# A change to a kernel

A Trainium2 kernel in Tile for eight cores. Each change is traced through the code before it is run; then its result is given, and at the end why.

## The inputs

From the reference program:

~~~python
kernel_name = 'mk_conv_seq_d2_conv_nhwc256_95fdbd'
~~~

The reference program's inputs, by name, type and shape, before any split over the cores:

~~~text
x: bfloat16 [4, 64, 256, 256]
L0_conv_z: bfloat16 [1, 256, 33]
L0_conv_Xw1: bfloat16 [33, 64]
L0_conv_Xb1: bfloat16 [64]
L0_conv_Xw2: bfloat16 [64, 64]
L0_conv_Xb2: bfloat16 [64]
L0_conv_Xw3: bfloat16 [64, 64]
L0_conv_Xb3: bfloat16 [64]
L0_conv_Xwo: bfloat16 [64, 64]
L0_conv_Xfreq: bfloat16 [1, 64]
L0_conv_Yw1: bfloat16 [33, 64]
L0_conv_Yb1: bfloat16 [64]
L0_conv_Yw2: bfloat16 [64, 64]
L0_conv_Yb2: bfloat16 [64]
L0_conv_Yw3: bfloat16 [64, 64]
L0_conv_Yb3: bfloat16 [64]
L0_conv_Ywo: bfloat16 [64, 64]
L0_conv_Yfreq: bfloat16 [1, 64]
L0_conv_bias: bfloat16 [64]
~~~

## The kernel

This version passes the check below.

~~~python
import math
import numpy as np
import ml_dtypes
import concourse.bass as bass
from concourse import mybir
from concourse.libnrt import PhysicalAddress, get_dma_mask_from_physical, logical_to_physical_core_id
BF = mybir.dt.bfloat16
F32 = mybir.dt.float32
ALU = mybir.AluOpType
ACT = mybir.ActivationFunctionType
POOL = mybir.EngineType.Pool
B, C, H, W = 4, 64, 256, 256
NCH = 8
NSAMP = -(-B * H * W // 9)
OFF = [4 * b % 9 for b in range(B)]
PW = 1160
IX = 136
MAGIC = 12582912.0
ROWS = 4096
def input_shard_spec():
    ax = ("core_a", "core_b", "hbm")
    return {
        "L0_conv_Xwo": (None, ax),
        "L0_conv_Ywo": (None, ax),
    }
def _decay_table():
    t = np.linspace(0.0, 1.0, 256).astype(np.float32)
    deltas = np.linspace(math.log(0.01) / 1.5, math.log(0.01) / 0.3, 64).astype(np.float32)
    d = np.exp(-t[None, :] * np.abs(deltas)[:, None]).astype(np.float32)
    tab = np.zeros((8, 16, 256), np.float32)
    for r in range(8):
        tab[r, 0:8] = d[8 * r:8 * r + 8] / 512.0
        tab[r, 8:16] = d[8 * r:8 * r + 8]
    return tab.reshape(128, 256)
def rev(ap, start, n):
    return bass.AP(ap.tensor, ap.offset + start, [list(ap.ap[0]), [-1, n]])
def kernel(tc, ins, outs):
    nc = tc.nc
    out = outs[0]
    x = ins["x"]
    L = lambda n: ins["L0_conv_" + n]
    dec_d = nc.inline_tensor(_decay_table(), name="decay_tab")
    idb_d = nc.inline_tensor(np.eye(128, dtype=np.float32).astype(ml_dtypes.bfloat16), name="ident_b")
    idf_np = np.zeros((128, 4, 64), np.float32)
    idf_np[0:64, 0] = idf_np[64:128, 0] = np.eye(64)
    idf_np[0:64, 1] = idf_np[0:64, 2] = 1.5 * np.eye(64)
    idf_np[0:64, 3] = 0.01 * np.eye(64)
    idf_d = nc.inline_tensor(idf_np.reshape(128, 256), name="ident_f")
    pid = nc.sync.partition_id()
    keep = tc.sbuf_pool(name="keep", bufs=1)
    keepp = keep.__enter__()
    X = [keepp.tile([128, ROWS], BF, name=f"X{b}") for b in range(B)]
    O = X
    Xr = {b: keepp.tile([128, ROWS], BF, name=f"Xr{b}") for b in range(1, B)}
    early = [keepp.tile([128, ROWS], BF, name=f"early{k}") for k in range(3)]
    Y = [keepp.tile([128, NCH, 2, 256], BF, name=f"Y{k}") for k in range(2)]
    xs = [keepp.tile([128, NCH, 2, 256], BF, name=f"xs{b}") for b in range(B)]
    BD = keepp.tile([128, 128], BF, name="BD")
    BR = keepp.tile([128, 128], BF, name="BR")
    nb = keepp.tile([128, 1], F32, name="nb")
    flag = keepp.tile([1, 8], F32, name="flag")
    flags = [keepp.tile([1, 8, 8], F32, name=f"flags{k}") for k in range(4)]
    psA = tc.psum_pool(name="psA", bufs=2)
    psa = psA.__enter__()
    convc = tc.sbuf_pool(name="conv", bufs=1)
    cp = convc.__enter__()
    A = [cp.tile([128, 2, PW], BF, name=f"A{c}") for c in range(NCH)]
    TX = [cp.tile([128, 256], BF, name=f"TX{c}") for c in range(NCH)]
    TY = [cp.tile([128, 424], BF, name=f"TY{c}") for c in range(NCH)]
    XS = cp.tile([128, 9, NCH, 32], BF, name="XS")
    Cs = cp.tile([128, 8, NCH, 36], BF, name="Cs")
    Z = cp.tile([128, 9, NCH, 36], BF, name="Z")
    idx = cp.tile([128, 432], BF, name="idx")
    idb = idx[:, IX:IX + 128]
    bcol = cp.tile([128, 1], BF, name="bcol")
    bcolf = cp.tile([128, 1], F32, name="bcolf")
    idf = cp.tile([128, 4, 64], F32, name="idf")
    ones1 = cp.tile([1, 128], BF, name="ones1")
    biasb = cp.tile([1, 8], BF, name="biasb")
    biasc = cp.tile([128, 8], F32, name="biasc")
    hrev = cp.tile([16, 512], BF, name="hrev")
    G = cp.tile([128, 65], F32, name="G")
    Gall = cp.tile([128, 8, 65], F32, name="Gall")
    ones64 = cp.tile([64, 128], F32, name="ones64")
    wz = cp.tile([128, 256], BF, name="wz")
    warm = cp.tile([1, 8], F32, name="warm")
    mlpc = tc.sbuf_pool(name="mlpc", bufs=1)
    mc = mlpc.__enter__()
    z_sb = mc.tile([128, 2, 34], BF, name="z_sb")
    zT = mc.tile([34, 256], F32, name="zT")
    W1b = mc.tile([34, 128], BF, name="W1b")
    W1 = mc.tile([34, 128], F32, name="W1")
    W23b = mc.tile([128, 2, 64], BF, name="W23b")
    WOb = mc.tile([128, 8], BF, name="WOb")
    W2 = mc.tile([128, 128], F32, name="W2")
    W3 = mc.tile([128, 128], F32, name="W3")
    WO = mc.tile([128, 16], F32, name="WO")
    brow = mc.tile([1, 2, 128], BF, name="brow")
    browf = mc.tile([1, 2, 128], F32, name="browf")
    ones1f = mc.tile([1, 256], F32, name="ones1f")
    frow = mc.tile([1, 128], BF, name="frow")
    fqB = mc.tile([128, 128], F32, name="fqB")
    dec = mc.tile([16, 256], F32, name="dec")
    sched = tc.manual_schedule()
    sched.__enter__()
    sy, sc, gp = nc.sync, nc.scalar, nc.gpsimd
    zd = L("z") if len(L("z").shape) == 2 else L("z")[0]
    def load_x(b, h):
        src = x[b, bass.ds(pid * NCH + 4 * h, 4)].rearrange("c (k p) w -> p (c k) w", p=128)
        sy.dma_start(out=xs[b][:, 4 * h:4 * h + 4], in_=src)
    def load_rows(b):
        for q in range(2):
            src = x[b, :, bass.ds(pid * 16 + 128 * q, 16), :].rearrange("c r w -> c (r w)")
            sy.dma_start(out=Xr[b][64 * q:64 * q + 64, :], in_=src)
    nc.vector.memset(z_sb[:, :, 33], 1.0)
    nc.vector.memset(wz[:], 0.0)
    nc.vector.memset(ones1[:], 1.0)
    def keep_warm(n):
        t = psa.tile([128, 256], F32, name="wt", tag="m")
        for _ in range(n):
            nc.tensor.matmul(t[:], wz[:, 0:128], wz[:], start=True, stop=True)
    nc.vector.memset(ones1f[:], 1.0)
    gp.memset(flag[:], 0.0)
    sy.dma_start(out=z_sb[:, :, 0:33], in_=zd.rearrange("(a p) e -> p a e", p=128))
    for k, n in enumerate("XY"):
        gp.dma_start(out=frow[0:1, 64 * k:64 * k + 64], in_=L(n + "freq")[:, :])
        sc.dma_start(out=W1b[0:33, 64 * k:64 * k + 64], in_=L(n + "w1")[:, :])
        sc.dma_start(out=W1b[33:34, 64 * k:64 * k + 64], in_=L(n + "b1")[None, :])
    nc.scalar.activation(warm[:], ones1[0:1, 0:8], ACT.Sin)
    sy.dma_start(out=idb, in_=idb_d[:, :])
    for l in range(1, 3):
        for k, n in enumerate("XY"):
            gp.dma_start(out=brow[0:1, l - 1, 64 * k:64 * k + 64], in_=L(f"{n}b{l + 1}")[None, :])
    for k, n in enumerate("XY"):
        sy.dma_start(out=W23b[64 * k:64 * k + 64, 0, :], in_=L(n + "w2")[:, :])
    load_x(0, 0)
    for k, n in enumerate("XY"):
        sy.dma_start(out=W23b[64 * k:64 * k + 64, 1, :], in_=L(n + "w3")[:, :])
    load_x(1, 0)
    for k, n in enumerate("XY"):
        sy.dma_start(out=WOb[64 * k:64 * k + 64, :], in_=L(n + "wo")[:, :])
    sy.dma_start(out=dec[:], in_=dec_d[bass.ds(pid * 16, 16), :])
    sy.dma_start(out=biasb[:], in_=L("bias")[bass.ds(pid * NCH, NCH)][None, :])
    load_x(2, 0)
    load_x(3, 0)
    nc.vector.memset(W2[:], 0.0)
    nc.vector.memset(W3[:], 0.0)
    nc.vector.memset(WO[:], 0.0)
    gp.memset(idx[:, 0:IX], 0.0)
    gp.memset(idx[:, IX + 128:432], 0.0)
    gp.memset(hrev[:, 256:512], 0.0)
    gp.memset(XS[:, :, :, 29:32], 0.0)
    gp.memset(XS[:, 4:9, :, 0], 0.0)
    for c in range(NCH):
        gp.memset(TY[c][:, 0:8], 0.0)
        gp.memset(TY[c][:, 264:424], 0.0)
        for k in range(2):
            a = A[c][:, k, :]
            gp.memset(bass.AP(a.tensor, a.offset + 256, [list(a.ap[0]), [288, 4], [1, 40]]), 0.0)
    gp.memset(Z[:, 8, :, :], 1.0)
    gp.memset(ones64[:], 1.0)
    gp.memset(BD[:], 0.0)
    gp.memset(BR[:], 0.0)
    if True:
        mp = mc
        pz = psa.tile([34, 256], BF, name="pz", tag="m")
        for a in range(2):
            nc.tensor.transpose(pz[:, 128 * a:128 * a + 128], z_sb[:, a, :], idb)
        nc.vector.tensor_copy(zT[:], pz[:])
        pf = psa.tile([128, 128], F32, name="pf", tag="c")
        nc.tensor.matmul(pf[:], ones1[:], frow[:], start=True, stop=True)
        nc.vector.tensor_scalar(fqB[:], pf[:], 1.0 / (2.0 * math.pi), None, ALU.mult)
        nc.vector.tensor_tensor(W1[:], W1b[:], fqB[0:34, :], ALU.mult)
        pms = [psa.tile([128, 256], F32, name="pm", tag=t) for t in ("s1", "s2", "c")]
        fb = fqB[0:1, :]
        fv = bass.AP(fb.tensor, fb.offset, [list(fb.ap[0]), [0, 2], [1, 128]])
        nc.vector.tensor_tensor(browf[:], brow[:], fv, ALU.mult)
        def widen(l):
            for k in range(2):
                p = slice(64 * k, 64 * k + 64)
                if l < 2:
                    nc.vector.tensor_tensor((W2, W3)[l][p, p], W23b[p, l, :], fqB[p, p], ALU.mult)
                else:
                    nc.vector.tensor_copy(WO[p, 8 * k:8 * k + 8], WOb[p, :])
        hprev = [zT[:, 0:128], zT[:, 128:256]]
        for l, Wl in enumerate((W1, W2, W3)):
            hn = []
            for f in range(2):
                nc.tensor.matmul(pms[l][:, 128 * f:128 * f + 128], Wl[:], hprev[f], start=(l == 0), stop=(l == 0 or f == 1))
            for f in range(2):
                pm = pms[l][:, 128 * f:128 * f + 128]
                t = mp.tile([128, 128], F32, name="t", tag=f"t{f}")
                nf = mp.tile([128, 128], F32, name="nf", tag=f"nf{f}")
                h = mp.tile([128, 128], F32, name="h", tag=f"h{f}")
                nc.vector.tensor_scalar(t[:], pm, MAGIC, None, ALU.add)
                nc.vector.scalar_tensor_tensor(nf[:], t[:], MAGIC, pm, ALU.subtract, ALU.subtract)
                nc.scalar.activation(h[:], nf[:], ACT.Sin, scale=-6.283185)
                hn.append(h[:])
            if l == 2:
                keep_warm(6)
            if l < 2:
                nc.tensor.matmul(pms[l + 1][:], browf[0:1, l, :], ones1f[:], start=True, stop=False)
            hprev = hn
            widen(l)
        po = psa.tile([16, 256], F32, name="po", tag="m")
        for f in range(2):
            nc.tensor.matmul(po[:, 128 * f:128 * f + 128], WO[:], hprev[f], start=True, stop=True)
        nc.vector.tensor_tensor(rev(hrev[:, :], 255, 256), po[:], dec[:], ALU.mult)
    mlpc.__exit__(None, None, None)
    def strip_src(row):
        s = hrev[row:row + 1, :]
        return bass.AP(s.tensor, s.offset, [list(s.ap[0]), [1, 128], [1, 256]])
    def strips(c):
        sy.dma_start(out=TX[c][:], in_=strip_src(c))
        gp.dma_start(out=TY[c][:, 8:264], in_=strip_src(8 + c))
    load_x(0, 1)
    strips(0)
    strips(1)
    for c in range(2, 5):
        load_x(c - 1, 1)
        strips(c)
    for c in range(5, NCH):
        strips(c)
    sy.dma_start(out=bcol[0:64, :], in_=L("bias")[:, None])
    sy.dma_start(out=bcol[64:128, :], in_=L("bias")[:, None])
    for b in range(1, B):
        load_rows(b)
    sy.dma_start(out=idf[:], in_=idf_d[:, :].rearrange("p (a s) -> p a s", a=4))
    pb = psa.tile([128, 8], F32, name="pb", tag="m")
    nc.tensor.matmul(pb[:], ones1[:], biasb[:], start=True, stop=True)
    nc.vector.tensor_copy(biasc[:], pb[:])
    gp.tensor_copy(bcolf[:], bcol[:])
    def sampled_x(h):
        for t in range(3):
            px = psa.tile([128, 3, 4, 32], F32, name="px", tag="c")
            for u in range(3):
                s = 3 * t + u
                i0 = 0 if s < 4 else 1
                for hc in range(2):
                    for b in range(B):
                        j = IX + (2 * s) % 9 - OFF[b] - 128 * hc
                        xv = xs[b][:, 4 * h, hc, :]
                        src = bass.AP(xv.tensor, xv.offset + s + 252 - 9 * i0, [list(xv.ap[0]), [512, 4], [-9, 29 - i0]])
                        nc.tensor.matmul(px[32 * b:32 * b + 32, u, :, i0:29], idx[:, j:j + 280:9], src, start=(hc == 0), stop=(hc == 1))
            bb = biasc[:, 4 * h:4 * h + 4]
            for s0, s1, i0 in ((3 * t, min(3 * t + 3, 4), 0), (max(3 * t, 4), 3 * t + 3, 1)):
                if s1 <= s0:
                    continue
                bv = bass.AP(bb.tensor, bb.offset, [list(bb.ap[0]), [0, s1 - s0], [1, 4], [0, 29 - i0]])
                nc.vector.tensor_tensor(XS[:, s0:s1, 4 * h:4 * h + 4, i0:29], px[:, s0 - 3 * t:s1 - 3 * t, :, i0:29], bv, ALU.mult)
    def stage1(c, b):
        p1 = psa.tile([128, 2, 256], F32, name="p1", tag=("s1", "s2")[b % 2])
        for wc in range(2):
            nc.tensor.matmul(p1[:, wc, :], xs[b][:, c, 0, 128 * wc:128 * wc + 128], rev(TX[c][:, :], 255, 256), start=True, stop=False)
            nc.tensor.matmul(p1[:, wc, 128:256], xs[b][:, c, 1, 128 * wc:128 * wc + 128], rev(TX[c][:, :], 255, 128), start=False, stop=True)
        o = 288 * b + OFF[b]
        if b % 2:
            nc.vector.tensor_copy(A[c][:, :, o:o + 256], p1[:])
        else:
            nc.scalar.copy(A[c][:, :, o:o + 256], p1[:])
    def sampled(c):
        pc = psa.tile([128, 8, 36], F32, name="pc", tag="c")
        for t in range(3):
            n = (16, 4)[t == 2]
            for k in range(3):
                for g in range(4):
                    s, m0 = (8, 32 * g) if t == 2 else (4 * t + g, 0)
                    r = (2 * s) % 9
                    if k < 2:
                        j = 8 + 3 - s + 128 * k
                        lhs = TY[c][:, j:j + 280:9]
                        av = A[c][:, k, :]
                        src = bass.AP(av.tensor, av.offset + r + 9 * m0, [list(av.ap[0]), [9 * n, 8], [9, n]])
                    else:
                        lhs = XS[:, s, c, :]
                        src = idx[:, IX + m0:IX + m0 + 8 * n].rearrange("p (d j) -> p d j", d=8)
                    nc.tensor.matmul(pc[32 * g:32 * g + 32, :, 16 * t:16 * t + n], lhs, src, start=(k == 0), stop=(k == 2))
        if c % 2:
            nc.vector.tensor_copy(Cs[:, :, c, :], pc[:])
        else:
            nc.scalar.copy(Cs[:, :, c, :], pc[:])
    sampled_x(0)
    keep_warm(6)
    for c in range(NCH):
        for b in range(B):
            stage1(c, b)
        if c == 3:
            sampled_x(1)
        if c % 2 == 0 and c > 0:
            sampled(c - 2)
            sampled(c - 1)
    sampled(NCH - 2)
    sampled(NCH - 1)
    nc.scalar.activation(warm[:], ones1[0:1, 0:8], ACT.Sqrt)
    todo = {b: list(range(NCH)) for b in range(B)}
    def image(b, act):
        c = todo[b].pop(0)
        count[0] += 1
        p2 = psa.tile([128, 2, 256], F32, name="p2", tag=("s1", "s2")[count[0] % 2])
        o = 288 * b + OFF[b]
        for e in range(2):
            nc.tensor.matmul(p2[:, e, :], A[c][:, 0, o + 128 * e:o + 128 * e + 128], rev(TY[c][:, :], 8 + 255, 256), start=True, stop=False)
            nc.tensor.matmul(p2[:, e, 128:256], A[c][:, 1, o + 128 * e:o + 128 * e + 128], rev(TY[c][:, :], 8 + 255, 128), start=False, stop=True)
        y = Y[b % 2][:, c]
        if b == 0:
            nc.vector.scalar_tensor_tensor(y, xs[b][:, c], biasc[:, c:c + 1], p2[:], ALU.mult, ALU.add)
        else:
            (nc.scalar.copy if act else nc.vector.tensor_copy)(y, p2[:])
    count = [0]
    def on_dve():
        image(0, False)
    def on_act():
        image(1, True)
    def apply(b):
        for k in range(8):
            pa = psa.tile([128, 512], F32, name="pa", tag=("s1", "s2")[k % 2])
            f = slice(512 * k, 512 * k + 512)
            if b >= 1:
                nc.tensor.matmul(pa[:], BR[:], Xr[b][:, f], start=True, stop=False)
            nc.tensor.matmul(pa[:], BD[:], X[b][:, f], start=(b == 0), stop=True)
            o = O[b][:, 512 * k:512 * k + 512]
            if k % 2 == 0:
                nc.scalar.activation(o, pa[:], ACT.Identity, bias=nb[:])
            else:
                nc.vector.tensor_scalar(o, pa[:], nb[:], None, ALU.add)
    ov = out.rearrange("b c h w -> b c (h w)")
    issued = []
    def store_piece(r, b, tile, f0, f1):
        dst = ov[b].rearrange("c (q f) -> q c f", q=2)[:, :, r * ROWS + f0:r * ROWS + f1]
        i = sy.dma_start(out=dst, in_=tile[:, f0:f1])
        if len(issued) >= 12:
            tc.add_manual_dep(i.ins, issued[-2].ins.name, mybir.DependencyInfo(mybir.DependencyClass.Sync, mybir.DependencyReason.DATA), reason="queue depth")
        issued.append(i)
    def store(b, n=2):
        for h in range(n):
            store_piece(0, b, O[b], ROWS // n * h, ROWS // n * (h + 1))
    np_c = tc.sbuf_pool(name="nsp", bufs=1)
    npl = np_c.__enter__()
    with tc.collective(replica_groups=[list(range(8))], shared_outs=[Z[:], Gall[:], X[0][:], X[1][:]], sems=48) as cc:
        inc = cc.remote_dma_broadcast_einops(Z[:, 0:8], Cs[:], remote_sem=cc.sems[0], rearrange="R p S c j -> S p R c j")
        cc.wait_inc(cc.sems[0], inc, acquire=[Z[:]])
        def send_bulk(h, b, sem):
            i = 0
            for e in range(2):
                i += h.remote_dma_broadcast_einops(X[b][64 * e:64 * e + 64, :], Y[b % 2][:, :, e, :], remote_sem=sem, rearrange="R (S r) c w -> S (R c) (r w)")
            h.wait_inc(sem, i, acquire=[X[b][:]])
        for _ in range(4):
            on_dve()
            on_act()
        pg = psa.tile([128, 72], F32, name="pg", tag="c")
        for j in range(36):
            nc.tensor.matmul(pg[64 * (j % 2):64 * (j % 2) + 64, :], Z[:, 0:8, :, j].rearrange("p r c -> p (r c)"), Z[:, 0:9, :, j].rearrange("p r c -> p (r c)"), start=(j < 2), stop=(j >= 34))
        nc.scalar.copy(G[:], pg[:, 0:65])
        inc = cc.remote_dma_broadcast_einops(Gall[:], G[:], remote_sem=cc.sems[1], repeat="R p f -> S p R f")
        cc.wait_inc(cc.sems[1], inc, acquire=[Gall[:]])
        for _ in range(4):
            on_act()
            on_dve()
        gr = npl.tile([128, 65], F32, name="gr", tag="gr")
        nc.vector.tensor_reduce(gr[:], Gall[:].rearrange("p r f -> p f r"), mybir.AxisListType.X, ALU.add)
        I64, I15, I15x2, I001 = idf[0:64, 0, :], idf[0:64, 1, :], idf[0:64, 1:3, :].rearrange("p a f -> p (a f)"), idf[0:64, 3, :]
        for b in range(2):
            send_bulk(cc, b, cc.sems[2 + b])
        def small(name, shape):
            return npl.tile(shape, F32, name=name, tag=name)
        def product(name, P, R, n=64):
            t = psa.tile([64, n], F32, name=name, tag="m")
            nc.tensor.matmul(t[:], I15, R, start=True, stop=False)
            nc.tensor.matmul(t[:], P, R, start=False, stop=True)
            return t
        pgs = psa.tile([64, 65], F32, name="pgs", tag="m")
        nc.tensor.matmul(pgs[:], idf[:, 0, :], gr[:], start=True, stop=True)
        keep_warm(2)
        cov = small("cov", [64, 64])
        nc.vector.scalar_tensor_tensor(cov[:], pgs[:, 0:64], 1.0 / NSAMP, I001, ALU.mult, ALU.add)
        Zc = small("Zc0", [64, 65])
        nc.scalar.mul(Zc[:, 64:65], pgs[:, 64:65], 1.0 / NSAMP)
        nc.scalar.copy(Zc[:, 0:64], I64)
        sq = small("sq", [64, 64])
        rss = small("rss", [64, 1])
        nc.vector.scalar_tensor_tensor(sq[:], cov[:], 1.0, cov[:], ALU.mult, ALU.mult, accum_out=rss[:])
        pc2 = psa.tile([64, 64], F32, name="pc2", tag="m")
        nc.tensor.matmul(pc2[:], cov[:], cov[:], start=True, stop=True)
        pn = psa.tile([128, 1], F32, name="pn", tag="c")
        nc.tensor.matmul(pn[:], ones64[:], rss[:], start=True, stop=True)
        keep_warm(2)
        ch = small("ch", [64, 64])
        nc.vector.tensor_scalar(ch[:], cov[:], -1.125, None, ALU.mult)
        nrm = small("nrm", [128, 2])
        inv = small("inv", [128, 2])
        C2 = small("C2", [64, 64])
        C2s = small("C2s", [64, 64])
        C3s = small("C3s", [64, 64])
        nc.scalar.copy(C2[:], pc2[:])
        nc.scalar.activation(nrm[:, 0:1], pn[:], ACT.Sqrt)
        pc3 = psa.tile([64, 64], F32, name="pc3", tag="m")
        nc.tensor.matmul(pc3[:], cov[:], C2[:], start=True, stop=True)
        keep_warm(4)
        nc.vector.tensor_scalar(C2s[:], C2[:], 0.75, None, ALU.mult)
        nc.vector.reciprocal(inv[:, 0:1], nrm[:, 0:1])
        nc.scalar.mul(C3s[:], pc3[:], -0.125)
        a = inv[0:64, 0:1]
        nc.vector.scalar_tensor_tensor(C3s[:], C3s[:], a, C2s[:], ALU.mult, ALU.add)
        nc.vector.scalar_tensor_tensor(C3s[:], C3s[:], a, ch[:], ALU.mult, ALU.add)
        P = small("P1", [64, 64])
        nc.vector.tensor_scalar(P[:], C3s[:], a, None, ALU.mult)
        T = small("T1", [64, 64])
        nc.vector.tensor_tensor(T[:], P[:], I15, ALU.add)
        P0 = small("P0", [64, 64])
        nc.vector.tensor_scalar(P0[:], cov[:], a, -0.5, ALU.mult, ALU.mult)
        nc.scalar.activation(nrm[:, 1:2], nrm[:, 0:1], ACT.Sqrt)
        for it in range(1, 4):
            pS = product("pS", P[:], P[:])
            S = small(f"S{it}", [64, 64])
            nc.scalar.copy(S[:], pS[:])
            if it == 1:
                pz0 = product("pz0", P0[:], Zc[:], 65)
                Zc = small("Zc1", [64, 65])
                nc.vector.tensor_copy(Zc[:], pz0[:])
                nc.vector.reciprocal(inv[:, 1:2], nrm[:, 1:2])
                ib = small("ib", [128, 1])
                ninv = small("ninv", [128, 1])
                nc.vector.tensor_tensor(ib[:], inv[:, 1:2], bcolf[:], ALU.mult)
                nc.vector.tensor_scalar(ninv[:], inv[:, 1:2], -1.0, None, ALU.mult)
            keep_warm(2)
            pP = psa.tile([64, 64], F32, name="pP", tag="m")
            nc.tensor.matmul(pP[:], T[:], S[:], start=True, stop=True)
            Pn = small(f"P{it + 1}", [64, 64])
            nc.scalar.copy(Pn[:], pP[:])
            pZ = psa.tile([64, 65], F32, name="pZ", tag="m")
            nc.tensor.matmul(pZ[:], T[:], Zc[:], start=True, stop=True)
            keep_warm(2)
            T = small(f"T{it + 1}", [64, 64])
            nc.vector.tensor_tensor(T[:], Pn[:], I15, ALU.add)
            Zc = small(f"Zc{it + 1}", [64, 65])
            nc.vector.tensor_copy(Zc[:], pZ[:])
            P = Pn
        halves = []
        for h in range(2):
            p = slice(64 * h, 64 * h + 64)
            pD = psa.tile([128, 65], F32, name="pD", tag="m")
            nc.tensor.matmul(pD[p, :], T[:], Zc[:], start=True, stop=True)
            halves.append((p, pD))
        (p, q), (pD, qD) = [[h[i] for h in halves] for i in range(2)]
        keep_warm(4)
        nc.vector.tensor_scalar(BD[p, p], pD[p, 0:64], inv[p, 1:2], None, ALU.mult)
        nc.scalar.mul(BD[q, q], qD[q, 0:64], inv[q, 1:2])
        nc.vector.tensor_scalar(nb[p, :], pD[p, 64:65], inv[p, 1:2], -1.0, ALU.mult, ALU.mult)
        nc.scalar.mul(nb[q, :], qD[q, 64:65], ninv[q, :])
        nc.vector.tensor_scalar(BR[p, p], pD[p, 0:64], ib[p, :], None, ALU.mult)
        nc.scalar.mul(BR[q, q], qD[q, 0:64], ib[q, :])
    groups = [list(range(8))]
    def gather(k, moves, bulk=(), stream=None):
        tiles = [t for _, _, t in moves]
        n = len(tiles)
        with tc.collective(replica_groups=groups, shared_outs=tiles + [X[b][:] for b in bulk] + [flags[k][:]], sems=n + 2 + len(bulk), stream=stream) as g:
            done = g.sems[n + 1]
            for arm in tc.SwitchCoreId([POOL], n=256):
                base = arm.logical - arm.logical % 8
                rank = arm.logical % 8
                phys = [logical_to_physical_core_id(base + r, arm.node_id_4, trn_type="TRN2") for r in range(8)]
                dpa = PhysicalAddress.from_phys(phys[0])
                mask = [get_dma_mask_from_physical(phys[r], phys[0]) for r in range(8)]
                mine = [O[b][:] for r, b, _ in moves if r == rank]
                for n_, (r, b, t) in enumerate(moves):
                    if r == rank:
                        g.remote_dma(t, O[b][:], remote_sem=g.sems[n_], pid=dpa.pnc, routing_id=dpa.rid, dma_engine_mask=mask[r], local_sem=done)
                if mine:
                    g.wait_inc(done, len(mine) * bin(mask[rank]).count("1"), acquire_for_writing=mine)
                else:
                    g.wait_entry_barrier(synchronizes=[nb[:]])
                if rank == 0:
                    for n_, (r, b, t) in enumerate(moves):
                        g.wait_inc(g.sems[n_], bin(mask[r]).count("1"), acquire=[t])
            i = g.remote_dma_broadcast_einops(flags[k][:], flag[:], remote_sem=g.sems[n], repeat="R p f -> S p R f", local_sem=done)
            for n_, b in enumerate(bulk):
                send_bulk(g, b, g.sems[n + 2 + n_])
            g.wait_inc(done, nc.gpsimd.remote_dma_broadcast_local_sem_inc, acquire_for_writing=[flag[:]], block_collective=True)
            g.wait_inc(g.sems[n], i, acquire=[flags[k][:]])
    def store_all(moves):
        with tc.If(pid == 0):
            for r, b, t in moves:
                store_piece(r, b, t, 0, ROWS)
    apply(0)
    with tc.If(pid == 0):
        store(0, 4)
    apply(1)
    with tc.If(pid == 0):
        store(1)
    for c in range(NCH):
        image(2, c % 2 == 0)
    for c in range(NCH):
        image(3, c % 2 == 0)
    free = [t[:].rearrange("p c e w -> p (c e w)") for t in xs] + [t[:] for t in early]
    g0 = [(r, 0, free[r - 1]) for r in range(1, 8)]
    gather(0, g0, bulk=[2, 3])
    store_all(g0)
    np_c.__exit__(None, None, None)
    convc.__exit__(None, None, None)
    apply(2)
    apply(3)
    with tc.If(pid == 0):
        store(2)
        store(3)
    with tc.sbuf_pool(name="slots", bufs=1, reuse_waits="tile") as slp:
        free += [slp.tile([128, ROWS], BF, name=f"slot{k}")[:] for k in range(9)]
        free += [t[:].rearrange("p c e w -> p (c e w)") for t in Y] + [Xr[b][:] for b in Xr]
        g1 = [(r, b, (free[7:18] + free)[7 * b - 7 + r - 1]) for b in (1, 2) for r in range(1, 8)]
        gather(1, g1, stream="second")
        store_all(g1)
        g2 = [(r, 3, (free[3:7] + free[18:])[r - 1]) for r in range(1, 8)]
        gather(2, g2)
        store_all(g2)
    sched.__exit__(None, None, None)
    psA.__exit__(None, None, None)
    keep.__exit__(None, None, None)
~~~

## The check

Each version is built for the chip and then run in the instruction-level simulator with its race detector on. The run must end, and the outputs must be finite and agree with the reference within bounds. A version can fail by a data race, a semaphore race, a deadlock, NaN or inf, wrong values, a read of memory that it has not written, or a refusal by the build. The simulator fills memory that was never written with NaN and refuses most reads of bytes that still belong to an earlier tile. Tile gives a tile its slot at its first write; tiles of one tag take their slots in the order in which the code first writes them, while other ready work may be reordered; a deadlock over slots is found when the kernel is built.

## Change 1, to the kernel above

~~~diff
--- before.py
+++ after.py
@@ -15,6 +15,7 @@
 OFF = [4 * b % 9 for b in range(B)]
 PW = 1160
 IX = 136
+ACT_B0 = (5, 7)
 MAGIC = 12582912.0
 ROWS = 4096
 def input_shard_spec():
@@ -77,12 +78,13 @@
     idf = cp.tile([128, 4, 64], F32, name="idf")
     ones1 = cp.tile([1, 128], BF, name="ones1")
     biasb = cp.tile([1, 8], BF, name="biasb")
+    DB = cp.tile([128, 2, 128], BF, name="DB")
     biasc = cp.tile([128, 8], F32, name="biasc")
     hrev = cp.tile([16, 512], BF, name="hrev")
     G = cp.tile([128, 65], F32, name="G")
     Gall = cp.tile([128, 8, 65], F32, name="Gall")
     ones64 = cp.tile([64, 128], F32, name="ones64")
-    wz = cp.tile([128, 256], BF, name="wz")
+    wz = Cs[:].rearrange("p a b c -> p (a b c)")[:, 0:256]
     warm = cp.tile([1, 8], F32, name="warm")
     mlpc = tc.sbuf_pool(name="mlpc", bufs=1)
     mc = mlpc.__enter__()
@@ -113,12 +115,12 @@
             src = x[b, :, bass.ds(pid * 16 + 128 * q, 16), :].rearrange("c r w -> c (r w)")
             sy.dma_start(out=Xr[b][64 * q:64 * q + 64, :], in_=src)
     nc.vector.memset(z_sb[:, :, 33], 1.0)
-    nc.vector.memset(wz[:], 0.0)
+    nc.vector.memset(wz, 0.0)
     nc.vector.memset(ones1[:], 1.0)
     def keep_warm(n):
         t = psa.tile([128, 256], F32, name="wt", tag="m")
         for _ in range(n):
-            nc.tensor.matmul(t[:], wz[:, 0:128], wz[:], start=True, stop=True)
+            nc.tensor.matmul(t[:], wz[:, 0:128], wz, start=True, stop=True)
     nc.vector.memset(ones1f[:], 1.0)
     gp.memset(flag[:], 0.0)
     sy.dma_start(out=z_sb[:, :, 0:33], in_=zd.rearrange("(a p) e -> p a e", p=128))
@@ -230,6 +232,8 @@
     nc.tensor.matmul(pb[:], ones1[:], biasb[:], start=True, stop=True)
     nc.vector.tensor_copy(biasc[:], pb[:])
     gp.tensor_copy(bcolf[:], bcol[:])
+    for k, c in enumerate(ACT_B0):
+        gp.tensor_scalar(DB[:, k, :], idb, biasc[:, c:c + 1], None, ALU.mult)
     def sampled_x(h):
         for t in range(3):
             px = psa.tile([128, 3, 4, 32], F32, name="px", tag="c")
@@ -292,25 +296,35 @@
     sampled(NCH - 2)
     sampled(NCH - 1)
     nc.scalar.activation(warm[:], ones1[0:1, 0:8], ACT.Sqrt)
-    todo = {b: list(range(NCH)) for b in range(B)}
-    def image(b, act):
-        c = todo[b].pop(0)
+    todo = [(b, c) for b in range(B) for c in range(NCH)]
+    count = [0]
+    images = []
+    def image():
+        b, c = todo.pop(0)
         count[0] += 1
         p2 = psa.tile([128, 2, 256], F32, name="p2", tag=("s1", "s2")[count[0] % 2])
         o = 288 * b + OFF[b]
+        add = b == 0 and c in ACT_B0
         for e in range(2):
             nc.tensor.matmul(p2[:, e, :], A[c][:, 0, o + 128 * e:o + 128 * e + 128], rev(TY[c][:, :], 8 + 255, 256), start=True, stop=False)
+            if add:
+                nc.tensor.matmul(p2[:, e, :], DB[:, ACT_B0.index(c), :], xs[b][:, c, e], start=False, stop=False)
             nc.tensor.matmul(p2[:, e, 128:256], A[c][:, 1, o + 128 * e:o + 128 * e + 128], rev(TY[c][:, :], 8 + 255, 128), start=False, stop=True)
+        images.append((b, c, add, p2))
+    def evac(eng):
+        b, c, add, p2 = images.pop(0)
         y = Y[b % 2][:, c]
-        if b == 0:
+        if b == 0 and not add:
             nc.vector.scalar_tensor_tensor(y, xs[b][:, c], biasc[:, c:c + 1], p2[:], ALU.mult, ALU.add)
         else:
-            (nc.scalar.copy if act else nc.vector.tensor_copy)(y, p2[:])
-    count = [0]
-    def on_dve():
-        image(0, False)
-    def on_act():
-        image(1, True)
+            (nc.scalar.copy if eng is sc else nc.vector.tensor_copy)(y, p2[:])
+        if c == NCH - 1 and b < 3:
+            send_bulk(cc, b, cc.sems[2 + b])
+    def both(*engs):
+        for e in engs:
+            image()
+            evac(e)
+    ve = nc.vector
     def apply(b):
         for k in range(8):
             pa = psa.tile([128, 512], F32, name="pa", tag=("s1", "s2")[k % 2])
@@ -336,119 +350,116 @@
             store_piece(0, b, O[b], ROWS // n * h, ROWS // n * (h + 1))
     np_c = tc.sbuf_pool(name="nsp", bufs=1)
     npl = np_c.__enter__()
-    with tc.collective(replica_groups=[list(range(8))], shared_outs=[Z[:], Gall[:], X[0][:], X[1][:]], sems=48) as cc:
+    def send_bulk(h, b, sem):
+        i = 0
+        for e in range(2):
+            i += h.remote_dma_broadcast_einops(X[b][64 * e:64 * e + 64, :], Y[b % 2][:, :, e, :], remote_sem=sem, rearrange="R (S r) c w -> S (R c) (r w)")
+        h.wait_inc(sem, i, acquire=[X[b][:]])
+    with tc.collective(replica_groups=[list(range(8))], shared_outs=[Z[:], Gall[:], X[0][:], X[1][:], X[2][:]], sems=48) as cc:
         inc = cc.remote_dma_broadcast_einops(Z[:, 0:8], Cs[:], remote_sem=cc.sems[0], rearrange="R p S c j -> S p R c j")
         cc.wait_inc(cc.sems[0], inc, acquire=[Z[:]])
-        def send_bulk(h, b, sem):
-            i = 0
-            for e in range(2):
-                i += h.remote_dma_broadcast_einops(X[b][64 * e:64 * e + 64, :], Y[b % 2][:, :, e, :], remote_sem=sem, rearrange="R (S r) c w -> S (R c) (r w)")
-            h.wait_inc(sem, i, acquire=[X[b][:]])
-        for _ in range(4):
-            on_dve()
-            on_act()
+        both(ve, ve, ve, ve, ve, sc, ve, sc)
         pg = psa.tile([128, 72], F32, name="pg", tag="c")
         for j in range(36):
             nc.tensor.matmul(pg[64 * (j % 2):64 * (j % 2) + 64, :], Z[:, 0:8, :, j].rearrange("p r c -> p (r c)"), Z[:, 0:9, :, j].rearrange("p r c -> p (r c)"), start=(j < 2), stop=(j >= 34))
         nc.scalar.copy(G[:], pg[:, 0:65])
         inc = cc.remote_dma_broadcast_einops(Gall[:], G[:], remote_sem=cc.sems[1], repeat="R p f -> S p R f")
         cc.wait_inc(cc.sems[1], inc, acquire=[Gall[:]])
-        for _ in range(4):
-            on_act()
-            on_dve()
+        both(sc, ve, sc, sc, sc, sc)
         gr = npl.tile([128, 65], F32, name="gr", tag="gr")
         nc.vector.tensor_reduce(gr[:], Gall[:].rearrange("p r f -> p f r"), mybir.AxisListType.X, ALU.add)
-        I64, I15, I15x2, I001 = idf[0:64, 0, :], idf[0:64, 1, :], idf[0:64, 1:3, :].rearrange("p a f -> p (a f)"), idf[0:64, 3, :]
-        for b in range(2):
-            send_bulk(cc, b, cc.sems[2 + b])
+        I15, I001 = idf[0:64, 1, :], idf[0:64, 3, :]
         def small(name, shape):
             return npl.tile(shape, F32, name=name, tag=name)
-        def product(name, P, R, n=64):
-            t = psa.tile([64, n], F32, name=name, tag="m")
-            nc.tensor.matmul(t[:], I15, R, start=True, stop=False)
-            nc.tensor.matmul(t[:], P, R, start=False, stop=True)
-            return t
         pgs = psa.tile([64, 65], F32, name="pgs", tag="m")
         nc.tensor.matmul(pgs[:], idf[:, 0, :], gr[:], start=True, stop=True)
-        keep_warm(2)
+        image()
         cov = small("cov", [64, 64])
         nc.vector.scalar_tensor_tensor(cov[:], pgs[:, 0:64], 1.0 / NSAMP, I001, ALU.mult, ALU.add)
-        Zc = small("Zc0", [64, 65])
-        nc.scalar.mul(Zc[:, 64:65], pgs[:, 64:65], 1.0 / NSAMP)
-        nc.scalar.copy(Zc[:, 0:64], I64)
+        mean = small("mean", [64, 1])
+        nc.scalar.mul(mean[:], pgs[:, 64:65], 1.0 / NSAMP)
+        evac(sc)
         sq = small("sq", [64, 64])
         rss = small("rss", [64, 1])
         nc.vector.scalar_tensor_tensor(sq[:], cov[:], 1.0, cov[:], ALU.mult, ALU.mult, accum_out=rss[:])
-        pc2 = psa.tile([64, 64], F32, name="pc2", tag="m")
+        pc2 = psa.tile([64, 64], F32, name="pc2", tag="c")
         nc.tensor.matmul(pc2[:], cov[:], cov[:], start=True, stop=True)
-        pn = psa.tile([128, 1], F32, name="pn", tag="c")
+        pn = psa.tile([128, 1], F32, name="pn", tag="m")
         nc.tensor.matmul(pn[:], ones64[:], rss[:], start=True, stop=True)
-        keep_warm(2)
-        ch = small("ch", [64, 64])
-        nc.vector.tensor_scalar(ch[:], cov[:], -1.125, None, ALU.mult)
+        image()
+        C2 = small("C2", [64, 64])
+        nc.scalar.copy(C2[:], pc2[:])
+        inv = small("inv", [128, 2])
         nrm = small("nrm", [128, 2])
-        inv = small("inv", [128, 2])
-        C2 = small("C2", [64, 64])
-        C2s = small("C2s", [64, 64])
-        C3s = small("C3s", [64, 64])
-        nc.scalar.copy(C2[:], pc2[:])
         nc.scalar.activation(nrm[:, 0:1], pn[:], ACT.Sqrt)
-        pc3 = psa.tile([64, 64], F32, name="pc3", tag="m")
+        nc.scalar.activation(nrm[:, 1:2], nrm[:, 0:1], ACT.Sqrt)
+        evac(sc)
+        nc.vector.reciprocal(inv[:, 0:1], nrm[:, 0:1])
+        pc3 = psa.tile([64, 64], F32, name="pc3", tag="c")
         nc.tensor.matmul(pc3[:], cov[:], C2[:], start=True, stop=True)
-        keep_warm(4)
-        nc.vector.tensor_scalar(C2s[:], C2[:], 0.75, None, ALU.mult)
-        nc.vector.reciprocal(inv[:, 0:1], nrm[:, 0:1])
-        nc.scalar.mul(C3s[:], pc3[:], -0.125)
+        image()
+        evac(sc)
         a = inv[0:64, 0:1]
-        nc.vector.scalar_tensor_tensor(C3s[:], C3s[:], a, C2s[:], ALU.mult, ALU.add)
-        nc.vector.scalar_tensor_tensor(C3s[:], C3s[:], a, ch[:], ALU.mult, ALU.add)
+        a2 = small("a2", [64, 2])
+        nc.vector.tensor_scalar(a2[:, 0:1], a, a, 0.75, ALU.mult, ALU.mult)
+        nc.vector.tensor_scalar(a2[:, 1:2], a2[:, 0:1], a, -1.0 / 6.0, ALU.mult, ALU.mult)
+        V = small("V", [64, 64])
+        nc.vector.tensor_scalar(V[:], cov[:], a, -1.125, ALU.mult, ALU.mult)
+        nc.vector.scalar_tensor_tensor(V[:], C2[:], a2[:, 0:1], V[:], ALU.mult, ALU.add)
         P = small("P1", [64, 64])
-        nc.vector.tensor_scalar(P[:], C3s[:], a, None, ALU.mult)
-        T = small("T1", [64, 64])
-        nc.vector.tensor_tensor(T[:], P[:], I15, ALU.add)
-        P0 = small("P0", [64, 64])
-        nc.vector.tensor_scalar(P0[:], cov[:], a, -0.5, ALU.mult, ALU.mult)
-        nc.scalar.activation(nrm[:, 1:2], nrm[:, 0:1], ACT.Sqrt)
+        nc.vector.scalar_tensor_tensor(P[:], pc3[:], a2[:, 1:2], V[:], ALU.mult, ALU.add)
         for it in range(1, 4):
-            pS = product("pS", P[:], P[:])
+            pS = psa.tile([64, 64], F32, name="pS", tag="m")
+            nc.tensor.matmul(pS[:], P[:], P[:], start=True, stop=True)
+            if it > 1:
+                evac(sc)
+                evac(sc)
+            T = small(f"T{it}", [64, 64])
+            nc.vector.tensor_tensor(T[:], P[:], I15, ALU.add)
             S = small(f"S{it}", [64, 64])
-            nc.scalar.copy(S[:], pS[:])
+            nc.vector.scalar_tensor_tensor(S[:], P[:], 1.5, pS[:], ALU.mult, ALU.add)
+            image()
             if it == 1:
-                pz0 = product("pz0", P0[:], Zc[:], 65)
                 Zc = small("Zc1", [64, 65])
-                nc.vector.tensor_copy(Zc[:], pz0[:])
+                nc.vector.tensor_scalar(Zc[:, 0:64], cov[:], a, -0.5, ALU.mult, ALU.mult)
+                nc.vector.tensor_tensor(Zc[:, 0:64], Zc[:, 0:64], I15, ALU.add)
+                pm1 = psa.tile([64, 1], F32, name="pm1", tag="c")
+                nc.tensor.matmul(pm1[:], Zc[:, 0:64], mean[:], start=True, stop=True)
+                nc.scalar.copy(Zc[:, 64:65], pm1[:])
+            pP = psa.tile([64, 64], F32, name="pP", tag="c")
+            nc.tensor.matmul(pP[:], T[:], S[:], start=True, stop=True)
+            pZ = psa.tile([64, 65], F32, name="pZ", tag="m")
+            nc.tensor.matmul(pZ[:], T[:], Zc[:], start=True, stop=True)
+            image()
+            if it < 3:
+                P = small(f"P{it + 1}", [64, 64])
+                nc.scalar.copy(P[:], pP[:])
+            else:
+                T = small("T4", [64, 64])
+                nc.vector.tensor_tensor(T[:], pP[:], I15, ALU.add)
+            Zc = small(f"Zc{it + 1}", [64, 65])
+            (nc.vector.tensor_copy if it < 3 else nc.scalar.copy)(Zc[:], pZ[:])
+            if it == 1:
                 nc.vector.reciprocal(inv[:, 1:2], nrm[:, 1:2])
                 ib = small("ib", [128, 1])
                 ninv = small("ninv", [128, 1])
                 nc.vector.tensor_tensor(ib[:], inv[:, 1:2], bcolf[:], ALU.mult)
                 nc.vector.tensor_scalar(ninv[:], inv[:, 1:2], -1.0, None, ALU.mult)
-            keep_warm(2)
-            pP = psa.tile([64, 64], F32, name="pP", tag="m")
-            nc.tensor.matmul(pP[:], T[:], S[:], start=True, stop=True)
-            Pn = small(f"P{it + 1}", [64, 64])
-            nc.scalar.copy(Pn[:], pP[:])
-            pZ = psa.tile([64, 65], F32, name="pZ", tag="m")
-            nc.tensor.matmul(pZ[:], T[:], Zc[:], start=True, stop=True)
-            keep_warm(2)
-            T = small(f"T{it + 1}", [64, 64])
-            nc.vector.tensor_tensor(T[:], Pn[:], I15, ALU.add)
-            Zc = small(f"Zc{it + 1}", [64, 65])
-            nc.vector.tensor_copy(Zc[:], pZ[:])
-            P = Pn
         halves = []
         for h in range(2):
             p = slice(64 * h, 64 * h + 64)
-            pD = psa.tile([128, 65], F32, name="pD", tag="m")
+            pD = psa.tile([128, 65], F32, name="pD", tag=("c", "m")[h])
             nc.tensor.matmul(pD[p, :], T[:], Zc[:], start=True, stop=True)
             halves.append((p, pD))
         (p, q), (pD, qD) = [[h[i] for h in halves] for i in range(2)]
-        keep_warm(4)
         nc.vector.tensor_scalar(BD[p, p], pD[p, 0:64], inv[p, 1:2], None, ALU.mult)
         nc.scalar.mul(BD[q, q], qD[q, 0:64], inv[q, 1:2])
         nc.vector.tensor_scalar(nb[p, :], pD[p, 64:65], inv[p, 1:2], -1.0, ALU.mult, ALU.mult)
         nc.scalar.mul(nb[q, :], qD[q, 64:65], ninv[q, :])
         nc.vector.tensor_scalar(BR[p, p], pD[p, 0:64], ib[p, :], None, ALU.mult)
         nc.scalar.mul(BR[q, q], qD[q, 0:64], ib[q, :])
+        while images:
+            evac(sc)
     groups = [list(range(8))]
     def gather(k, moves, bulk=(), stream=None):
         tiles = [t for _, _, t in moves]
@@ -487,13 +498,10 @@
     apply(1)
     with tc.If(pid == 0):
         store(1)
-    for c in range(NCH):
-        image(2, c % 2 == 0)
-    for c in range(NCH):
-        image(3, c % 2 == 0)
+    both(*[(ve, sc)[i % 2] for i in range(len(todo))])
     free = [t[:].rearrange("p c e w -> p (c e w)") for t in xs] + [t[:] for t in early]
     g0 = [(r, 0, free[r - 1]) for r in range(1, 8)]
-    gather(0, g0, bulk=[2, 3])
+    gather(0, g0, bulk=[3])
     store_all(g0)
     np_c.__exit__(None, None, None)
     convc.__exit__(None, None, None)
~~~

### Trace

1. The diff, in order.
   - `ACT_B0 = (5, 7)` and a bf16 tile `DB` [128,2,128] (512 bytes per partition) are added.
   - `wz` stops being a tile and becomes the first 256 columns of `Cs`; its memset and `keep_warm` follow.
   - `DB` is filled on GpSimd.
   - `image` splits into `image()` (PE, tags s1/s2) and `evac(eng)` (DVE or ACT, writes `Y`), with one list `todo` of 32 pairs. `evac` also issues `send_bulk` on `cc`.
   - `X[2]` joins the outputs of `cc`; images are interleaved with the Newton chain.
   - The chain is rewritten on tags c and m, and its `keep_warm` calls go.
   - The tail becomes `both` over what is left of `todo`, and `gather(0, ...)` has `bulk=[3]`.

2. `wz` over `Cs`. Does a warm matmul read conv data or unwritten bytes? `nc.vector.memset(wz, 0.0)` writes all 256 columns before the first `keep_warm(6)`. The second call follows `sampled_x(0)`, and the first `sampled(0)`, which writes `Cs`, comes later, so Tile has a WAR edge. Every call inside the collective is removed. `sampled` for c = 0..7 rewrites all of `Cs` before it is sent. This closes.

3. `DB`. `gp.tensor_scalar(DB[:, k, :], idb, biasc[:, c:c + 1], ...)` has only SBUF operands, so the Trainium skill's ban on GpSimd touching PSUM is not met. `biasc` is written by `tensor_copy(biasc[:], pb[:])` just before, and `idb` by its DMA at the start. The matmul adds sum over k of DB[k,m]·xs[k,c,e,n] = bias_c·xs[m,c,e,n], shape [128,256], the same term as the old `scalar_tensor_tensor`.
   In the bank, e=0 starts, adds DB and adds the right half. Then e=1 starts, which clears bits but not data; the Trainium skill's PSUM page says `first_mm` clears only bits, and the e=0 group is already complete. The values hold.

4. Engine choices. The first `both` has 8 entries: c=5 and c=7 go to `sc`, exactly `ACT_B0`; the other six go to `ve`, where `scalar_tensor_tensor` reads one PSUM operand. Images of b>0 are plain copies. This closes.

5. The algebra. Old: P = -1.125aC + 0.75a²C2 - 0.125a³C3. New: `a2[:,0]` = 0.75a², `a2[:,1]` = 0.75a³·(-1/6) = -0.125a³, and V carries the other terms. S = P² + 1.5P matches `product`. Zc1's first 64 columns are -0.5aC + 1.5I, and column 64 is that symmetric matrix times `mean`. T4 = pP + 1.5I. `inv[:,1:2]`, `ib` and `ninv` are written at it=1, before BD, nb and BR. The values agree up to rounding.

6. PSUM slots. Could an image wait on an evac that sits behind it? Tags s1 and s2 have two slots each, so four images may be open. At it=1 two are opened, (2,1) and (2,2); at it=2 both are evacuated before two more open; likewise at it=3, and `while images` drains the last two. At most two are open at once.
   Tag c runs pc2, pc3, pm1, pP, pP, pP, pD; the third tile, pm1, needs pc2's reader, the C2 copy, which precedes it. pP at it=1 needs pc3's reader, the P1 write, also earlier. Tag m runs pgs, pn, pS, pZ and so on, each read before two more are written. No cycle.

7. Which evac sends, and inside which collective? Positions in `todo`:
   - first `both`: indices 0..7, b=0. The evac of (0,7) sends on `cc.sems[2]`;
   - second `both(sc, ve, sc, sc, sc, sc)`: six, 8..13, (1,0)..(1,5);
   - after pgs: 14, (1,6); after pn: 15, (1,7), whose evac sends on `cc.sems[3]`;
   - after pc3: 16, (2,0);
   - it=1: 17, 18; it=2: 19, 20; it=3: 21, 22, the last being (2,6).
   That makes 23 images. `while images: evac(sc)` evacuates (2,5) and (2,6), and there the `with tc.collective(...) as cc` block ends. (2,7), index 23, has not been popped.

8. Who issues it? After `apply(0)`, `apply(1)` and the stores, `both(*[(ve, sc)[i % 2] for i in range(len(todo))])` runs with len 9: (2,7), then (3,0)..(3,7). The first `evac(ve)` has b=2, c=7, so `if c == NCH - 1 and b < 3` holds and it calls `send_bulk(cc, 2, cc.sems[4])`.
   The Python name `cc` still resolves, but its `with` has exited. Two `remote_dma_broadcast_einops` calls and a `wait_inc` acquiring `X[2]` are asked of a closed collective. In every other place a remote DMA or wait is issued inside its own `with`. `gather(0, ...)` opens only afterwards and no longer declares `X[2]`, so nothing else carries the send.
   What `tc.collective` does on a call after its exit is not printed. Its semaphores, 48 taken at entry, and its shared outputs are scoped by the `with`. A builder check on a closed collective is the natural outcome; a lenient one would leave a semaphore wait outside the scope that owns the semaphore.

9. `Y[0]` reuse. Image (2,0) is now evacuated to `Y[0][:, 0]` inside `cc`, after the b=0 send read it. In the printed code `send_bulk` passes no `local_sem`, and its `wait_inc` acquires only `X[b]`. Whether the builder tracks the source read as an ordinary DMA read is not printed, so a race is possible but not established. Before the change these rewrites came after the `with`.

10. Send order. Bulk 0 is now sent before the G broadcast, and its wait needs only sends that each core has issued earlier. No cycle between cores.

11. Weighing. Arithmetic, slots and the `Cs` alias hold. The certain departure is the count of 23 in step 7: the bulk send of b=2 is issued through `cc` after its block has ended, on every build. It is met while tracing the kernel, before any run, so a refusal by the build ranks first. The `Y[0]` reuse is a possible race behind it. The uncertain point is a builder that accepts late use of the handle. The forecast is a build refusal.

Verdict before the run: the build refuses it (chance of passing: 30 in 100).

### Result

The version passed the check.

## Why change 1 passed

A near version was refused by the build:

~~~text
ValueError: Not enough space for pool "mlpc" with 10.5 kb per partition, max_allocated=0 in MemoryType.SB. There was 9.65625 kb per partition left
Pool allocated at kernel.py:106
~~~

From that version to this one (the hunks that bear on the fault; 5 others are left out):

~~~diff
--- before.py
+++ after.py
@@ -78,5 +79,5 @@
     ones1 = cp.tile([1, 128], BF, name="ones1")
     biasb = cp.tile([1, 8], BF, name="biasb")
-    DB = cp.tile([128, 4, 128], BF, name="DB")
+    DB = cp.tile([128, 2, 128], BF, name="DB")
     biasc = cp.tile([128, 8], F32, name="biasc")
     hrev = cp.tile([16, 512], BF, name="hrev")
@@ -84,5 +85,5 @@
     Gall = cp.tile([128, 8, 65], F32, name="Gall")
     ones64 = cp.tile([64, 128], F32, name="ones64")
-    wz = cp.tile([128, 256], BF, name="wz")
+    wz = Cs[:].rearrange("p a b c -> p (a b c)")[:, 0:256]
     warm = cp.tile([1, 8], F32, name="warm")
     mlpc = tc.sbuf_pool(name="mlpc", bufs=1)
@@ -115,10 +116,10 @@
             sy.dma_start(out=Xr[b][64 * q:64 * q + 64, :], in_=src)
     nc.vector.memset(z_sb[:, :, 33], 1.0)
-    nc.vector.memset(wz[:], 0.0)
+    nc.vector.memset(wz, 0.0)
     nc.vector.memset(ones1[:], 1.0)
     def keep_warm(n):
         t = psa.tile([128, 256], F32, name="wt", tag="m")
         for _ in range(n):
-            nc.tensor.matmul(t[:], wz[:, 0:128], wz[:], start=True, stop=True)
+            nc.tensor.matmul(t[:], wz[:, 0:128], wz, start=True, stop=True)
     nc.vector.memset(ones1f[:], 1.0)
     gp.memset(flag[:], 0.0)
@@ -232,6 +233,6 @@
     nc.vector.tensor_copy(biasc[:], pb[:])
     gp.tensor_copy(bcolf[:], bcol[:])
-    for c in range(4, NCH):
-        gp.tensor_scalar(DB[:, c - 4, :], idb, biasc[:, c:c + 1], None, ALU.mult)
+    for k, c in enumerate(ACT_B0):
+        gp.tensor_scalar(DB[:, k, :], idb, biasc[:, c:c + 1], None, ALU.mult)
     def sampled_x(h):
         for t in range(3):
@@ -307,5 +309,5 @@
             nc.tensor.matmul(p2[:, e, :], A[c][:, 0, o + 128 * e:o + 128 * e + 128], rev(TY[c][:, :], 8 + 255, 256), start=True, stop=False)
             if add:
-                nc.tensor.matmul(p2[:, e, :], DB[:, c - 4, :], xs[b][:, c, e], start=False, stop=False)
+                nc.tensor.matmul(p2[:, e, :], DB[:, ACT_B0.index(c), :], xs[b][:, c, e], start=False, stop=False)
             nc.tensor.matmul(p2[:, e, 128:256], A[c][:, 1, o + 128 * e:o + 128 * e + 128], rev(TY[c][:, :], 8 + 255, 128), start=False, stop=True)
         images.append((b, c, add, p2))
~~~

Space is where it could most easily have broken. The near version's message says pool `mlpc` needed 10.5 KiB per partition with 9.65625 left, short by 0.84375 KiB, or 864 bytes. It kept `wz = cp.tile([128, 256], BF, ...)`, 512 bytes, and `DB = cp.tile([128, 4, 128], BF, ...)`, 1024 bytes. The passing version makes `wz` a view of `Cs` and `DB` 512 bytes, which frees 1024. On this count, about 160 bytes are spare, and against the kernel before the change the two tiles cancel: plus 512, minus 512. The limit comes from the message, the sizes from the code.

The view is safe: its memset precedes the first warm matmul, and `sampled(0)` writes `Cs` only after the second `keep_warm(6)`. The smaller `DB` is safe because `DB[:, ACT_B0.index(c), :]` is read only under `add`, for c = 5 and 7, exactly the pair filled by `for k, c in enumerate(ACT_B0)`.

The late `send_bulk(cc, 2, cc.sems[4])` was accepted; the run shows this, while why the builder permits it is not printed. Its `wait_inc`, called without `block_collective=True`, only declares that `cc.sems[4]` will gain a count; this core's later accesses of `X[2]`, first the matmuls of `apply(2)`, wait for that count. `X[2][:]` is in the `shared_outs` of `cc`.

The trace in hindsight. Step 8 went wrong. The count it takes from step 7 is right: 23 images are issued inside the block, so (2,7) is evacuated afterwards and calls `send_bulk(cc, b, cc.sems[2 + b])`. It then took the end of the `with` to forbid the handle and to end the scope of its semaphores and shared outputs, though no printed line or skill page states that, and step 11 called a refusal the first fault met.

It also feared "a semaphore wait outside the scope that owns the semaphore". `h.wait_inc(sem, i, acquire=[X[b][:]])` has no `block_collective`, so it executes nothing and holds no engine. Step 10 likewise treats it as a wait; its conclusion still holds.

No step added up space. The printed `DB` and `wz` shapes show growth of 512 bytes and an equal saving; the near version, with a `DB` of 1024 bytes and no saving on `wz`, was refused for want of 864 bytes. Step 9 left the reuse of `Y[0]` open; the passing version has it, and the detector reported nothing. On a chip this is not run.

To carry over. When a change adds a tile to a nearly full pool and turns another into a view, add the bytes and check the view's first write and last read. Do not forecast a refusal for a collective handle used after its `with` unless a printed rule says so.
